# Start-up reordering: regrouping the token gathers and rescheduling expert 1 and 2 preparation around the first steps

A Trainium2 kernel in raw Bass, reviewed for correctness before it was run.

## The reference

~~~python
import numpy as np
import jax
import jax.numpy as jnp
def _softmax(x, axis=-1):
    return jax.nn.softmax(x, axis=axis)
def _gelu(x):
    return jax.nn.gelu(x, approximate=True)
def _silu(x):
    return jax.nn.silu(x)
def _sigmoid(x):
    return jax.nn.sigmoid(x)
def _layernorm(x, axis=-1, eps=1e-05):
    m = jnp.mean(x, axis=axis, keepdims=True)
    v = jnp.var(x, axis=axis, keepdims=True)
    return (x - m) / jnp.sqrt(v + eps)
def _scatter_add(tgt, idx, src, axis=0):
    return tgt.at[idx].add(src)
def _segment_sum(src, seg, n):
    return jax.ops.segment_sum(src, seg, n)
kernel_name = 'mk_flamingo_gated_d1_seqx_r4_e28f19'
def setup_inputs(seed: int=0):
    np.random.seed(seed)
    _w = jnp.asarray
    def _rec_inputs():
        import jax
        import jax.numpy as jnp
        _rk = jax.random.key(seed)
        x = -0.000125 + 0.9999 * jax.random.normal(jax.random.fold_in(_rk, 1), (4, 512, 512), jnp.float32)
        _lenS = 512 - jax.random.randint(jax.random.fold_in(_rk, 7), (4,), 0, max(1, 512 // 4) + 1, jnp.int32)
        _lenS2 = 512 - jax.random.randint(jax.random.fold_in(_rk, 8), (4,), 0, max(1, 512 // 4) + 1, jnp.int32)
        itok_BxS_13_99985 = jax.random.randint(jax.random.fold_in(_rk, 11), (4, 512), 13, 99986, jnp.int32)
        _ctx_2048P = jax.random.normal(jax.random.fold_in(_rk, 12), (4, 16, 512), jnp.float32)
        _ctx_2048c = jax.random.dirichlet(jax.random.fold_in(_rk, 512), 0.3 * jnp.ones((16,), jnp.float32), (4, 512))
        _ctx_2048t = jnp.einsum('bsk,bkd->bsd', _ctx_2048c, _ctx_2048P)
        _ctx_2048t = _ctx_2048t * jax.lax.rsqrt(jnp.mean(jnp.square(_ctx_2048t)) + 1e-12) * 0.953939
        ctx_2048 = 6.82029e-06 + 0.0200006 * (_ctx_2048t + 0.3 * jax.random.normal(jax.random.fold_in(_rk, 612), (4, 512, 512), jnp.float32))
        _g = jax.random.normal(jax.random.fold_in(_rk, 9001), (2, 1), jnp.float32)
        _g = jnp.sign(_g) * jnp.maximum(jnp.abs(_g), 1.0) + (_g == 0) * 1.0
        g_xattn = _g[0]
        g_ffn = _g[1]
        return (x, itok_BxS_13_99985, ctx_2048, g_xattn, g_ffn)
    x, itok_BxS_13_99985, ctx_2048, g_xattn, g_ffn = _rec_inputs()
    def _L0_xattn_setup():
        import jax, jax.numpy as jnp
        import numpy as np
        B, S, D = (4, 1024, 512)
        E = 4
        F = 2048 // E
        VOCAB = 25000
        key = jax.random.key(seed)
        k1, k2, k3, k4, k5 = jax.random.split(key, 5)
        hidden_states = jax.random.normal(k1, (B, S, D), dtype=jnp.float32)
        token_ids = jax.random.randint(k2, (B, S), 0, VOCAB, dtype=jnp.int64)
        Wg = jax.random.normal(k3, (E, F, D), dtype=jnp.float32) * 0.02
        Wu = jax.random.normal(k4, (E, F, D), dtype=jnp.float32) * 0.02
        Wd = jax.random.normal(k5, (E, D, F), dtype=jnp.float32) * 0.02
        return {'hidden_states': hidden_states, 'token_ids': token_ids, 'Wg': Wg, 'Wu': Wu, 'Wd': Wd}
    _L0_xattn_all = _L0_xattn_setup()
    _L0_xattn_in = {k: v for k, v in _L0_xattn_all.items() if k in ()}
    del _L0_xattn_all
    def _L0_ffn_setup():
        import jax, jax.numpy as jnp
        import numpy as np
        B, S, H, I = (1, 64, 512, 1536)
        def _quantized_matmul(x, w, scale):
            wq = w.astype(jnp.float8_e4m3fn).astype(x.dtype)
            y = jnp.einsum('bsi,io->bso', x, wq)
            return y * scale
        key = jax.random.key(seed)
        ks = jax.random.split(key, 7)
        return {'x': jax.random.normal(ks[0], (B, S, H), dtype=jnp.float32), 'gate_w': jax.random.normal(ks[1], (H, I), dtype=jnp.float32) * 0.02, 'up_w': jax.random.normal(ks[2], (H, I), dtype=jnp.float32) * 0.02, 'down_w': jax.random.normal(ks[3], (I, H), dtype=jnp.float32) * 0.02, 'gate_scale': jax.random.uniform(ks[4], (I,), dtype=jnp.float32, minval=0.5, maxval=1.5), 'up_scale': jax.random.uniform(ks[5], (I,), dtype=jnp.float32, minval=0.5, maxval=1.5), 'down_scale': jax.random.uniform(ks[6], (H,), dtype=jnp.float32, minval=0.5, maxval=1.5)}
    _L0_ffn_all = _L0_ffn_setup()
    _L0_ffn_in = {k: v for k, v in _L0_ffn_all.items() if k in ('gate_w', 'up_w', 'down_w', 'gate_scale', 'up_scale', 'down_scale')}
    del _L0_ffn_all
    return {'x': x, 'itok_BxS_13_99985': itok_BxS_13_99985, 'ctx_2048': ctx_2048, 'g_xattn': g_xattn, 'g_ffn': g_ffn, 'L0_ffn_gate_w': _L0_ffn_in['gate_w'], 'L0_ffn_up_w': _L0_ffn_in['up_w'], 'L0_ffn_down_w': _L0_ffn_in['down_w'], 'L0_ffn_gate_scale': _L0_ffn_in['gate_scale'], 'L0_ffn_up_scale': _L0_ffn_in['up_scale'], 'L0_ffn_down_scale': _L0_ffn_in['down_scale']}
def reference(x, itok_BxS_13_99985, ctx_2048, g_xattn, g_ffn, L0_ffn_gate_w, L0_ffn_up_w, L0_ffn_down_w, L0_ffn_gate_scale, L0_ffn_up_scale, L0_ffn_down_scale):
    import jax
    import jax.numpy as jnp
    def _L0_xattn_ref(hidden_states, token_ids, Wg, Wu, Wd):
        import jax, jax.numpy as jnp
        import numpy as np
        B, S, D = (4, 1024, 512)
        E = 4
        F = 2048 // E
        VOCAB = 25000
        tokens_per_expert = VOCAB // E
        tid = jnp.clip(token_ids, 0, VOCAB - 1)
        expert_ids = jnp.minimum(tid // tokens_per_expert, E - 1)
        out = jnp.zeros_like(hidden_states)
        for e in range(E):
            g = jax.nn.silu(jnp.einsum('bsd,fd->bsf', hidden_states, Wg[e]))
            u = jnp.einsum('bsd,fd->bsf', hidden_states, Wu[e])
            y = jnp.einsum('bsf,df->bsd', g * u, Wd[e])
            out = jnp.where((expert_ids == e)[..., None], y, out)
        return out
    def _L0_ffn_ref(x, gate_w, up_w, down_w, gate_scale, up_scale, down_scale):
        import jax, jax.numpy as jnp
        import numpy as np
        B, S, H, I = (1, 64, 512, 1536)
        def _quantized_matmul(x, w, scale):
            wq = w.astype(jnp.float8_e4m3fn).astype(x.dtype)
            y = jnp.einsum('bsi,io->bso', x, wq)
            return y * scale
        gate = jax.nn.silu(_quantized_matmul(x, gate_w, gate_scale))
        up = _quantized_matmul(x, up_w, up_scale)
        fuse = gate * up
        return _quantized_matmul(fuse, down_w, down_scale)
    x = x + jnp.tanh(g_xattn[0]) * _L0_xattn_ref(_layernorm(x, axis=-1), itok_BxS_13_99985, ctx_2048, ctx_2048, ctx_2048)
    x = x + jnp.tanh(g_ffn[0]) * _L0_ffn_ref(_layernorm(x, axis=-1), L0_ffn_gate_w, L0_ffn_up_w, L0_ffn_down_w, L0_ffn_gate_scale, L0_ffn_up_scale, L0_ffn_down_scale)
    return x
_drawn_inputs = setup_inputs
def setup_inputs(seed=0):
    import zlib
    import numpy as np
    out = dict(_drawn_inputs(seed))
    spreads = {}
    factors = {}
    for name, (base, spread) in spreads.items():
        noise = np.random.default_rng([zlib.crc32(name.encode()), seed]).standard_normal(out[name].shape)
        drawn = base * np.exp(spread * noise) if base else spread * noise
        out[name] = jnp.asarray(drawn.astype(out[name].dtype))
    for name, factor in factors.items():
        out[name] = (out[name] * factor).astype(out[name].dtype)
    return out
~~~

## The kernel before

This version passed the check below.

Parts that the change does not touch are left out, as marked.

~~~python
from contextlib import ExitStack
import concourse.bass as bass
from concourse import mybir
F32, F16, BF16, I32 = mybir.dt.float32, mybir.dt.float16, mybir.dt.bfloat16, mybir.dt.int32
ALU = mybir.AluOpType
ACT = mybir.ActivationFunctionType
AX = mybir.AxisListType
RMAX = bass.bass_isa.ReduceOp.max
ds = bass.ds
P = 128
LN_EPS = 1e-5
VOCAB, EXPERTS = 25000, 4
PER_EXPERT = VOCAB // EXPERTS
X_SCALE = 2.0 ** 11
POW2_MASK = 0x7F800000
FP8_STEP = 2.0 ** 20
FP8_FLOOR = FP8_STEP * 2.0 ** -6 * (1 + 2.0 ** -19)
def build(nc, x, token_ids, ctx, g_xattn, g_ffn, gate_w, up_w, down_w, gate_scale, up_scale, down_scale, out):
    B, S, D = x.shape
    TOK = B * S
    TILES = TOK // P
    E = ctx.shape[0]
    KC = D // P
    INNER = gate_w.shape[1]
    IC = INNER // P
    STEPS = TILES + E - 1
    GROUPS = TOK // 512
    TPG = TILES // GROUPS
    SLABS = 3 * IC
    EARLY = 22
    EARLY_NORMS = 18
    MORE_GU = 26
    LAST_DOWN = 32
# ... lines 34 to 36 left out
    ROUNDS = TILES + STATS1_LEAD + STATS2_LAG
# ... lines 38 to 45 left out
    with ExitStack() as stack:
        def sb(name, shape, dt):
            return stack.enter_context(nc.sbuf_tensor(name, shape, dt))
        def sem(name):
            return stack.enter_context(nc.semaphore(name))
# ... lines 51 to 63 left out
        x2n = sb("x2n", [P, D], F32)
        xTh = sb("xTh", [P, KC * P], F16)
        xTl = sb("xTl", [P, KC * P], F16)
        hTh = sb("hTh", [P, KC * P], F16)
        hTl = sb("hTl", [P, KC * P], F16)
# ... lines 69 to 158 left out
        bank = [stack.enter_context(nc.psum_tensor(f"bank{i}", [P, 512], F32)) for i in range(8)]
        Z, HT, XT, Y, X2T, SMALL = bank[0], bank[1], bank[2], bank[3], bank[4], bank[6]
        MT_SECOND = [bank[4], bank[3], bank[5], bank[7]]
        MT_NEXT = [bank[5], bank[7], bank[4]]
        MT_FIRST = [bank[5], bank[7], bank[0], bank[1]]
        ACC = [bank[0], bank[1], bank[2], bank[3]]
        GATE = [bank[5], bank[7]]
        UP = [bank[6], bank[4]]
        M_SUM = 192
# ... lines 168 to 181 left out
        order_done = sem("order_done")
        gathered = [sem(f"gathered{i}") for i in range(5)]
        mask_done = sem("mask_done")
        walk_done = sem("walk_done")
# ... lines 186 to 203 left out
        xT_done = sem("xT_done")
        xhi_done = sem("xhi_done")
        xlo_done = sem("xlo_done")
        z_done = sem("z_done")
        silu_done = sem("silu_done")
# ... lines 209 to 244 left out
        N_CONSTS = 14
# ... lines 246 to 265 left out
        def down_slab(c):
            return EARLY_NORMS + c if c < 2 * KC else LAST_DOWN + c - 2 * KC
        def experts(s, lo, code):
            if lo % 2 == 0:
                return code & 3, (code >> 2) & 3
            return (s - ((code >> 4) & 15)) & 3, code & 3
        def quantised(lo):
            return 0 if lo < 3 or lo >= STEPS else 1 if 6 <= lo < 12 or 14 <= lo < 18 else 2
# ... lines 274 to 325 left out
        def _(pool):
# ... lines 327 to 333 left out
            g.iota(iota_q[:], pattern=[[1, P]], base=0, channel_multiplier=0,
                   allow_small_or_imprecise_dtypes=True).then_inc(consts, 1)
            g.iota(tok_no[:], pattern=[[1, TILES]], base=0, channel_multiplier=TILES,
                   allow_small_or_imprecise_dtypes=True).then_inc(consts, 1)
            g.iota(step128[:], pattern=[[P, STEPS]], base=0, channel_multiplier=0,
                   allow_small_or_imprecise_dtypes=True).then_inc(consts, 1)
            g.iota(step_pos[:], pattern=[[P, STEPS]], base=0, channel_multiplier=1,
                   allow_small_or_imprecise_dtypes=True).then_inc(consts, 1)
            g.memset(cge[:, 0], 0.0).then_inc(consts, 1)
            g.memset(cge[:, E], 1.0).then_inc(consts, 1)
            pool.wait_ge(consts, N_CONSTS - 2)
            g.affine_select(out=ident[:], in_=zero[:], compare_op=ALU.not_equal, fill=1.0, base=0,
                            pattern=[[-1, P]], channel_multiplier=1).then_inc(consts, 1)
            g.affine_select(out=below[:], in_=ones[:], compare_op=ALU.is_gt, fill=0.0, base=0,
                            pattern=[[1, P]], channel_multiplier=-1).then_inc(consts, 1)
            pool.wait_ge(tile_eq_done, 1)
            g.tensor_tensor(tile_tok[:], tile_eq[:], tok_no[:].unsqueeze(2).to_broadcast([P, TILES, TILES]),
                            ALU.mult).then_inc(tile_tok_done, 1)
            pool.wait_ge(order_done, 1)
            def gather(t, done):
                g.indirect_dma_start(out=xs[:, t, :], out_offset=None, in_=x_rows[:],
                                     in_offset=bass.IndirectOffsetOnAxis(ap=order[:, t:t + 1], axis=0)
                                     ).then_inc(done, 16)
            def ln_scalars(r, slot, lo, hi):
                rr = slice(r, r + 1) if isinstance(r, int) else ds(r, 1)
                pool.wait_ge(mv_done, r + 1)
                g.tensor_tensor(ln_tab[:, rr, lo:hi, 0], prep[:, slot:slot + 1, lo:hi, 1], ln_half[:, :, lo:hi],
                                ALU.pow).then_inc(ln_chain, 1)
                pool.wait_ge(ln_chain, r + 1)
                g.tensor_tensor(ln_tab[:, rr, lo:hi, 1], prep[:, slot:slot + 1, lo:hi, 0], ln_tab[:, rr, lo:hi, 0],
                                ALU.mult).then_inc(ln_done, 1)
            def step_scalars(s, tile):
                g.tensor_tensor(step_ln[:, ds(s, 1), :], ln_tab[:, ds(tile, 1), 0, :],
                                mask[:, ds(s, 1)].unsqueeze(2).to_broadcast([P, 1, 2]),
                                ALU.mult).then_inc(step_ln_done, 1)
            def next_scalars(s):
                code = g.value_load(walk[0:1, ds(s, 1)], min_val=0, max_val=4095)
                step_scalars(s + 1, (code >> 4) & 15)
            for t in range(3):
                gather(t, gathered[min(t, 1)])
            ln_scalars(0, 0, 0, 1)
            pool.wait_ge(ln_done, 1)
            pool.wait_ge(mask_done, 1)
            step_scalars(0, 0)
            gather(3, gathered[1])
            for t in range(4, 7):
                gather(t, gathered[2])
            ln_scalars(1, 1, 0, 1)
            pool.wait_ge(ln_done, 2)
            pool.wait_ge(walk_done, 1)
            next_scalars(0)
            ln_scalars(2, 2, 0, 1)
            pool.wait_ge(ln_done, 3)
            next_scalars(1)
            for t in range(7, 10):
                gather(t, gathered[3])
            ln_scalars(3, 3, 0, 1)
            pool.wait_ge(ln_done, 4)
            next_scalars(2)
            for t in range(10, TILES):
                gather(t, gathered[4])
            def round_slab(n, slot):
                pool.wait_ge(big_done, n + 1)
                if not (isinstance(n, int) and n == 0):
                    pool.wait_ge(q_done, n)
                g.tensor_tensor(w_sum[:], ws[:, slot], w_big[:, slot], ALU.add).then_inc(sum_done, 1)
                pool.wait_ge(sum_done, n + 1)
                dst = W8[:, n, :] if isinstance(n, int) else W8[:, ds(n, 1), :].rearrange("p a n -> p (a n)")
                g.tensor_tensor(dst, w_sum[:], w_big[:, slot], ALU.subtract).then_inc(q_done, 1)
            def ffn_norm(i, lo, hi):
                pool.wait_ge(b2_done, i + 1)
                g.tensor_tensor(b_inv[:, lo:hi], b2c[:, lo:hi], mhalf[:, lo:hi], ALU.pow).then_inc(pool_f, 1)
                pool.wait_ge(pool_f, i + 1)
                g.tensor_scalar(f_top[:, lo:hi], b_inv[:, lo:hi], 2.0 ** 15 / 512, None,
                                ALU.mult).then_inc(binv_done, 1)
            def step(s, lo):
                if 1 <= lo < STEPS - 3:
                    pool.wait_ge(ln_done, s + 4)
                    next_scalars(s + 2)
                ln_scalars(s + STATS1_LEAD, lo % 2, 0 if lo + STATS1_LEAD < TILES else 1,
                           2 if lo >= STATS2_LAG else 1)
                slabs = slabs_of(s, lo)
                for i, n in enumerate(slabs):
                    if lo < STEPS - 1 or i == 0:
                        round_slab(n, slot_of(n, lo, i))
            for s in range(6):
                step(s, s)
            with pool.Fori(3, 6) as half:
                step(2 * half, 6)
                step(2 * half + 1, 7)
# ... lines 424 to 445 left out
        def _(act):
            a = nc.scalar
            def squares(e):
# ... lines 449 to 451 left out
                a.activation(junk[:], cs[:, e % 2].rearrange("p r d -> p (r d)"), ACT.Square,
                             accum_out=part_ssq[:, e:e + 1]).then_inc(ssq_done, 1)
            def expert_high(e, chunks, banks):
                act.wait_ge(mscale_done, e + 1)
                for k in chunks:
# ... lines 457 to 466 left out
            def x_high(s):
                act.wait_ge(xT_done, s + 1)
                a.activation(xTh[:], XT[:], ACT.Copy, scale=X_SCALE).then_inc(xhi_done, 1)
            def normalise2(tile):
                act.wait_ge(ln_done, tile + STATS2_LAG + STATS1_LEAD + 1)
                if not (isinstance(tile, int) and tile == 0):
                    act.wait_ge(x2T_done, tile)
                r = tile + STATS1_LEAD + STATS2_LAG
                a.activation(x2n[:], xs_tile(tile), ACT.Identity, scale=ln_col(r, 1, 0),
                             bias=ln_col(r, 1, 1)).then_inc(x2n_done, 1)
            def x2_high(tile, src):
                act.wait_ge(x2T_done, tile + 1)
                a.activation(x2_part(tile, 0), src[:].rearrange("p (k i) -> p k i", k=KC),
                             ACT.Copy, scale=X_SCALE).then_inc(x2hi_done, 1)
            def slab_abs(n, slot, count, before):
                act.wait_ge(w_in[slot], 16 * count)
                if before is not None:
                    act.wait_ge(q_done, before + 1)
                a.activation(w_big[:, slot], ws[:, slot], ACT.Abs, scale=FP8_STEP).then_inc(abs_done, 1)
            def slab_square(n, slot, count):
                act.wait_ge(q_done, n + 1)
                if not (isinstance(count, int) and count < 2):
                    act.wait_ge(norm_done, count - 1)
                w = W8[:, n, :] if isinstance(n, int) else W8[:, ds(n, 1), :].rearrange("p a n -> p (a n)")
                a.activation(sq[:, slot, :], w, ACT.Square).then_inc(sq_done, 1)
            def scale_down(c):
                act.wait_ge(fscale_done, 1 + c // (2 * KC))
                act.wait_ge(q_done, down_slab(c) + 1)
                w = W8[:, down_slab(c), :]
                a.activation(w, w, ACT.Copy, scale=f_inv[:, c:c + 1]).then_inc(scaled, 1)
            squares(0)
            act.wait_ge(params_in, 80)
            a.activation(tgx[:], gx[:], ACT.Tanh).then_inc(tanh_done, 1)
            a.activation(tgf[:], gf[:], ACT.Tanh).then_inc(tanh_done, 1)
            a.activation(warm[:], gx[:], ACT.Silu)
            expert_high(0, range(KC), MT_FIRST)
            squares(1)
            normalise(0, 0)
            x_high(0)
            squares(2)
            act.wait_ge(walk_done, 1)
            def step(s, lo):
                prev, nxt = lo >= 1, lo < STEPS - 1
                code = a.value_load(walk[0:1, ds(s, 1)], min_val=0, max_val=4095)
                e = code & 3
                if prev:
                    act.wait_ge(hT_done, s)
                    if lo >= 2:
                        act.wait_ge(y_done, s - 1)
                    a.activation(hTh[:], HT[:], ACT.Copy).then_inc(hhi_done, 1)
                if lo == 0:
                    expert_high(1, range(KC), MT_SECOND)
                if nxt:
                    act.wait_ge(xT_done, s + 1)
                    if lo >= 2:
                        act.wait_ge(x1_done, s - 1)
                    if lo == 0:
                        act.wait_ge(gathered[1], 48)
                    normalise(s + 1, (code >> 4) & 15)
                for i, n in enumerate(slabs_of(s, lo)):
                    slot = slot_of(n, lo, i)
                    if isinstance(n, int):
                        slab_abs(n, slot, slab_turn(n), slab_before(n))
                    else:
                        slab_abs(n, slot, (n - slot) >> 1, n - 2)
                if 1 <= lo < E - 1:
                    expert_high(lo + 1, range(KC - 1), MT_NEXT)
                act.wait_ge(z_done, s + 1)
                if prev:
                    act.wait_ge(h_done, s)
                a.activation(silu_z[:], Z[:], ACT.Silu, scale=z_scale[:, ds(e, 1)]).then_inc(silu_done, 1)
                if nxt:
                    x_high(s + 1)
                if 1 <= lo < E - 1:
                    expert_high(lo + 1, [KC - 1], MT_NEXT)
                if lo >= X2_LAG:
                    x2_high(s - X2_LAG, X2T)
                for i, n in enumerate(squared_of(s, lo)):
                    slab_square(n, (max(first_slab(lo) - 2, 0) + i) % 2, n)
                if lo + 1 >= X2_LAG:
                    normalise2(s + 1 - X2_LAG)
                if lo == 0:
                    squares(3)
            for s in range(6):
                step(s, s)
            with act.Fori(3, 6) as half:
                step(2 * half, 6)
                step(2 * half + 1, 7)
            step(12, 12)
            step(13, 13)
            with act.Fori(7, 9) as half:
                step(2 * half, 14)
                step(2 * half + 1, 15)
            step(STEPS - 1, STEPS - 1)
            def last_h_high():
                act.wait_ge(hT_done, STEPS)
                act.wait_ge(y_done, STEPS - 1)
                a.activation(hTh[:], HT[:], ACT.Copy).then_inc(hhi_done, 1)
            def gate_silu(g, c):
                act.wait_ge(gate_done, g * IC + c + 1)
                if isinstance(g, int) and g == 0 and c % (2 * KC) == 0:
                    act.wait_ge(fscale_done, 1 + c // (2 * KC))
                if not (isinstance(g, int) and g * IC + c < 2):
                    act.wait_ge(fuse_done, g * IC + c - 1)
                a.activation(sg[:, c % 2, :], GATE[c % 2][:], ACT.Silu,
                             scale=gate_mul[:, c:c + 1]).then_inc(sg_done, 1)
            def fuse_high(g, c):
                act.wait_ge(fuse_done, g * IC + c + 1)
                if not (isinstance(g, int) and g * IC + c < 2 or is_last_unit(g, c)):
                    act.wait_ge(down_done, g * IC + c - 1)
                a.activation(fuse_part(g, c, 0), fuse[:, c % 2, :], ACT.Copy).then_inc(fh_done, 1)
            def late_abs(c):
                for n in range(EARLY + 2 * c, min(EARLY + 2 * c + 2, SLABS)):
                    slab_abs(n, slab_slot(n), slab_turn(n), slab_before(n))
            def late_second(c):
                for i in range(2):
# ... lines 583 to 590 left out
            late_abs(0)
            x2_high(TILES - 3, XT)
            gate_silu(0, 0)
            normalise2(TILES - 2)
            scale_down(0)
            fuse_high(0, 0)
            x2_high(TILES - 2, XT)
            normalise2(TILES - 1)
            scale_down(1)
            gate_silu(0, 1)
            x2_high(TILES - 1, XT)
            fuse_high(0, 1)
            late_abs(1)
# ... lines 604 to 622 left out
        def _(dve):
# ... lines 624 to 629 left out
            mcount = [0]
            def expert_scale(e, between=None):
                c = slice(e, e + 1)
                dve.wait_ge(msum_done, e + 1)
# ... lines 634 to 687 left out
            def copy_order():
                dve.wait_ge(order_mm, 1)
                v.tensor_copy(order[:], SMALL[:, 128:128 + TILES]).then_inc(order_done, 1)
            expert_scale(0, copy_order)
            starts = [base[:, e * TILES:e * TILES + 1] for e in range(1, E)]
            for e in range(1, E):
# ... lines 694 to 718 left out
            v.tensor_scalar(walk_last[:], last_f[:], 4.0, None, ALU.mult).then_inc(walk_done, 1)
            dve.wait_ge(gathered[0], 16)
            v.bn_stats(stats[:, 0, 0, :], xs[:, 0, :]).then_inc(stats_done, 1)
            dve.wait_ge(sort_v, chained[0])
# ... lines 723 to 730 left out
            chained[0] += 1
            dve.wait_ge(aggregated, 1)
            prepare(0, 0, 1)
            dve.wait_ge(sort_v, chained[0])
            v.tensor_tensor(mask[:], cnt3[:], e_of[:], ALU.is_equal).then_inc(mask_done, 1)
            dve.wait_ge(scales_T, 1)
            v.tensor_copy(gs[:], SMALL[:, 160:160 + IC])
            v.tensor_copy(us[:], SMALL[:, 176:176 + IC]).then_inc(scales_done, 1)
            def expert_low(e, chunks, banks):
                dve.wait_ge(mscale_done, e + 1)
                for k in chunks:
                    w = slice((e * KC + k) * 512, (e * KC + k + 1) * 512)
                    dve.wait_ge(mhi_done, KC * e + k + 1)
                    v.scalar_tensor_tensor(out=Ml[:, w], in0=banks[k % len(banks)][:], scalar=m_scale[:, e:e + 1],
                                           in1=Mh[:, w], op0=ALU.mult, op1=ALU.subtract).then_inc(mlo_done, 1)
            def slab_big(n, slot):
                dve.wait_ge(abs_done, n + 1)
                v.tensor_scalar(w_big[:, slot], w_big[:, slot], FP8_FLOOR, None, ALU.max).then_inc(big_done, 1)
            def tile_stats(slot, which, tile):
                return v.bn_stats(stats[:, slot, which, :], xs_tile(tile))
            def aggregate(r, slot, lo, hi):
                dve.wait_ge(stats_done, r + 1)
                if not (isinstance(r, int) and r < STATS1_LEAD):
                    dve.wait_ge(ln_done, r - 1)
                dve.nop(nofuse=True)
                for i in range(lo, hi):
                    ins = v.bn_aggr(mv[:, slot, i, :], stats[:, slot, i, :])
                ins.then_inc(aggregated, 1)
                dve.wait_ge(aggregated, r + 1)
                dve.nop(nofuse=True)
                prepare(slot, lo, hi)
            def x_low(dst, src, high, ready, n):
                dve.wait_ge(ready, n)
                return v.scalar_tensor_tensor(out=dst, in0=src, scalar=X_SCALE, in1=high, op0=ALU.mult,
                                              op1=ALU.subtract)
            def x2_low(tile, src):
                return x_low(x2_part(tile, 1), src[:].rearrange("p (k i) -> p k i", k=KC), x2_part(tile, 0),
                             x2hi_done, tile + 1)
            def h_low(s, lo):
                dve.wait_ge(hhi_done, s + 1)
                if lo >= 1:
                    dve.wait_ge(y_done, s)
                v.tensor_tensor(hTl[:], HT[:], hTh[:], ALU.subtract).then_inc(hlo_done, 1)
            expert_low(0, range(KC), MT_FIRST)
            x_low(xTl[:], XT[:], xTh[:], xhi_done, 1).then_inc(xlo_done, 1)
            dve.wait_ge(gathered[1], 48)
            expert_scale(1)
            tile_stats(1, 0, 1).then_inc(stats_done, 1)
            aggregate(1, 1, 0, 1)
            def add_expert(s, e, tile, xn_reads):
                dve.wait_ge(y_done, s + 1)
                if xn_reads is not None:
                    dve.wait_ge(xn_done, xn_reads)
                row = xs_tile(tile)
                v.scalar_tensor_tensor(out=row, in0=Y[:], scalar=y_scale[:, ds(e, 1)], in1=row,
                                       op0=ALU.mult, op1=ALU.add).then_inc(x1_done, 1)
            fcount, nread = [0], [0]
            def ffn_norms(norms, a0, a1):
                if a0 == 0:
                    dve.wait_ge(scales_done, 1)
                    dve.wait_ge(norm_done, EARLY_NORMS)
                    v.tensor_copy(late_norms[:, 0:2 * KC], SMALL[:, 4 * KC * KC:4 * KC * KC + 2 * KC])
                for a in range(a0, a1):
                    src = norms[:, (a - a0) * 2 * KC * KC:(a - a0 + 1) * 2 * KC * KC]
                    ins = v.tensor_reduce(col_ssq[:, :, a * KC:(a + 1) * KC],
                                          src.rearrange("p (w k j) -> p w j k", w=2, k=KC), AX.X, ALU.add)
                link(ins, norms_read, nread)
                c = slice(a0 * KC, a1 * KC)
                v.tensor_tensor(nn[:, c], col_ssq[:, 0, c], col_ssq[:, 1, c], ALU.mult)
                link(v.tensor_tensor(gu[:, c], gs[:, c], us[:, c], ALU.mult), fchain, fcount)
                link(v.tensor_tensor(gu2[:, c], gu[:, c], gu[:, c], ALU.mult), fchain, fcount)
                link(v.tensor_tensor(b2[:, c], nn[:, c], gu2[:, c], ALU.mult), fchain, fcount)
                v.tensor_scalar(b2c[:, c], b2[:, c], 1e-30, 1e38, ALU.max, ALU.min).then_inc(b2_done, 1)
            def ffn_scales(i, a0, a1):
                c = slice(a0 * KC, a1 * KC)
                dve.wait_ge(binv_done, i + 1)
                link(v.tensor_scalar(f_scale[:, c].bitcast(I32), f_top[:, c].bitcast(I32), POW2_MASK, None,
                                     ALU.bitwise_and), fchain, fcount)
                v.tensor_scalar(gate_mul[:, c], gs[:, c], 1.0 / X_SCALE, None, ALU.mult)
                link(v.tensor_scalar(up_mul0[:, c], us[:, c], 1.0 / X_SCALE, None, ALU.mult), fchain, fcount)
                v.tensor_tensor(up_mul[:, c], up_mul0[:, c], f_scale[:, c], ALU.mult)
                v.reciprocal(f_inv[:, c], f_scale[:, c]).then_inc(fscale_done, 1)
            def round_stats(s, lo):
                if lo == 0:
                    dve.wait_ge(gathered[2], 48)
                if lo == 3:
                    dve.wait_ge(gathered[3], 48)
                if lo == 6:
                    dve.wait_ge(gathered[4], 96)
                first, last = (0 if lo + STATS1_LEAD < TILES else 1), (2 if lo >= STATS2_LAG else 1)
                slot = lo % 2
                if first == 0:
                    ins = tile_stats(slot, 0, s + STATS1_LEAD)
                if last == 2:
                    dve.wait_ge(x1_done, s - 1)
                    ins = tile_stats(slot, 1, s - STATS2_LAG)
                ins.then_inc(stats_done, 1)
                aggregate(s + STATS1_LEAD, slot, first, last)
            def product_h(s, lo, e):
                dve.wait_ge(silu_done, s + 1)
                if lo >= 1:
                    dve.wait_ge(hT_done, s)
                v.scalar_tensor_tensor(out=h[:], in0=Z[:], scalar=h_scale[:, ds(e, 1)], in1=silu_z[:],
                                       op0=ALU.mult, op1=ALU.mult).then_inc(h_done, 1)
            def first_step(code):
                expert_low(1, range(KC), MT_SECOND)
                tile_stats(2, 0, 2).then_inc(stats_done, 1)
                aggregate(2, 2, 0, 1)
                product_h(0, 0, code & 3)
                x_low(xTl[:], XT[:], xTh[:], xhi_done, 2).then_inc(xlo_done, 1)
                h_low(0, 0)
                expert_scale(2)
                tile_stats(3, 0, 3).then_inc(stats_done, 1)
                aggregate(3, 3, 0, 1)
                dve.wait_ge(tanh_done, 2)
                v.tensor_scalar(tgx24[:], tgx[:], 2.0 ** 24, None, ALU.mult).then_inc(gates_done, 1)
                dve.wait_ge(gates_done, 1)
                expert_y_scale(0)
                expert_y_scale(1)
            def step(s, lo, code):
                if lo == 0:
                    return first_step(code)
                prev, nxt = lo >= 1, lo < STEPS - 1
                e, e_prev = experts(s, lo, code)
                tile_prev = (code >> 8) & 15 if lo % 2 == 0 else (s - 1 - e_prev) & 15
                if lo >= 2:
                    h_low(s - 1, lo - 1)
                if lo in (2, 3):
                    round_stats(2 * lo - 4, 2 * lo - 4)
                if lo >= 3:
                    round_stats(s, lo)
                for i, n in enumerate(slabs_of(s, lo)):
                    slab_big(n, slot_of(n, lo, i))
                if lo + 1 < E:
                    expert_y_scale(lo + 1)
                    expert_low(lo + 1, range(KC - 1), MT_NEXT)
                product_h(s, lo, e)
                if nxt:
                    x_low(xTl[:], XT[:], xTh[:], xhi_done, s + 2).then_inc(xlo_done, 1)
                if lo + 1 < E:
                    expert_low(lo + 1, [KC - 1], MT_NEXT)
                if lo >= X2_LAG:
                    x2_low(s - X2_LAG, X2T).then_inc(x2lo_done, 1)
                if lo == STEPS - 1:
                    ffn_norms(SMALL, 0, 2)
                if prev:
                    add_expert(s - 1, e_prev, tile_prev, s + 2 if nxt else None)
                if lo + 2 < E:
                    expert_scale(lo + 2)
                if lo == 2:
                    round_stats(1, 1)
                if lo == 4:
                    v.tensor_scalar(dsb[:], dsc[:], tgf[:, 0:1], None, ALU.mult).then_inc(gates_done, 1)
            def two_steps(half, lo):
                code = v.value_load(walk[0:1, ds(2 * half, 1)], min_val=0, max_val=4095)
                step(2 * half, lo, code)
                if lo < STEPS - 1:
                    step(2 * half + 1, lo + 1, code)
            for half in range(3):
                two_steps(half, 2 * half)
# ... lines 891 to 917 left out
            def unit_low(g, c):
# ... lines 919 to 922 left out
                v.tensor_tensor(fuse_part(g, c, 1), fuse[:, c % 2, :], fuse_part(g, c, 0),
                                ALU.subtract).then_inc(fl_done, 1)
            x2_low(TILES - 3, XT).then_inc(x2lo_done, 1)
            late_slabs(0)
            unit_fuse(0, 0)
# ... lines 928 to 931 left out
            unit_low(0, 0)
            x2_low(TILES - 2, XT).then_inc(x2lo_done, 1)
            unit_fuse(0, 1)
            x2_low(TILES - 1, XT).then_inc(acc_free, TPG)
            unit_low(0, 1)
            late_slabs(1)
# ... lines 938 to 970 left out
        def _(pe):
# ... lines 972 to 983 left out
            t_.matmul(SMALL[:, 64:128], ones[:], onehot[:], start=True, stop=True).then_inc(counts_done, 1)
            def expert_turn(e, chunks, banks):
                pe.wait_ge(ctx_in[e % 2], 16 * (e // 2 + 1))
                for k in chunks:
# ... lines 988 to 999 left out
            def expert_sum(e):
# ... lines 1001 to 1006 left out
                t_.matmul(dst, ones32[:], part_ssq[:, e:e + 1], start=True,
                          stop=True).then_inc(msum_done, 1)
            keep_warm(XT, 22)
            expert_turn(0, range(KC - 1), MT_FIRST)
            expert_sum(0)
            pe.wait_ge(tile_tok_done, 1)
            pe.wait_ge(rank_read, 1)
            for c in range(TILES):
                if c % (TILES // 2) == 0:
                    pe.wait_ge(row_hot_done, c // (TILES // 2) + 1)
                ins = t_.matmul(SMALL[:, 128:128 + TILES], row_hot[:, c, :], tile_tok[:, c, :],
                                start=(c == 0), stop=(c == TILES - 1))
            ins.then_inc(order_mm, 1)
            pe.wait_ge(params_in, 80)
            pe.wait_ge(order_done, 1)
            t_.matmul(SMALL[:, 160:160 + IC], gs_rows[:], ident[0:IC, 0:IC], is_transpose=True, start=True, stop=True)
            t_.matmul(SMALL[:, 176:176 + IC], us_rows[:], ident[0:IC, 0:IC], is_transpose=True, start=True,
                      stop=True).then_inc(scales_T, 1)
            expert_turn(0, [KC - 1], MT_FIRST)
            expert_turn(1, range(KC // 2), MT_SECOND)
            keep_warm(XT, 36)
            expert_turn(1, range(KC // 2, KC), MT_SECOND)
            expert_sum(1)
            pe.wait_ge(xn_done, 1)
            transpose4(XT, xn, xT_done)
            pe.wait_ge(walk_done, 1)
            def product(dst, e, high, low, done):
                n = 0
                for k in range(KC):
                    mh = Mh[:, ds(e * (KC * 512) + k * 512, 512)]
                    ml = Ml[:, ds(e * (KC * 512) + k * 512, 512)]
                    for lhs, rhs in ((high, mh), (high, ml), (low, mh)):
                        ins = t_.matmul(dst[:], lhs[:, k * P:(k + 1) * P], rhs, start=(n == 0), stop=(n == 3 * KC - 1))
                        n += 1
                ins.then_inc(done, 1)
            def turn_h(s):
                pe.wait_ge(h_done, s + 1)
                transpose4(HT, h, hT_done)
            def turn_x2(tile, dst):
                pe.wait_ge(x2n_done, tile + 1)
                if not (isinstance(tile, int) and tile == 0):
                    pe.wait_ge(x2lo_done, tile)
                transpose4(dst, x2n, x2T_done)
            def product_y(s, e):
                pe.wait_ge(hlo_done, s + 1)
                if not (isinstance(s, int) and s == 0):
                    pe.wait_ge(x1_done, s)
                product(Y, e, hTh, hTl, y_done)
            def step(s, lo, code):
                e, e_prev = experts(s, lo, code)
                if lo == 1:
                    expert_turn(lo + 1, range(KC - 1), MT_NEXT)
                if lo >= 1:
                    if lo >= 2:
                        pe.wait_ge(hlo_done, s - 1)
                    turn_h(s - 1)
                if 2 <= lo < E - 1:
                    expert_turn(lo + 1, range(KC - 1), MT_NEXT)
                pe.wait_ge(mlo_done, KC * (min(lo, E - 1) + 1))
                if lo == 0:
                    keep_warm(Z, 12)
                pe.wait_ge(xlo_done, s + 1)
                product(Z, e, xTh, xTl, z_done)
                if lo < STEPS - 1:
                    pe.wait_ge(xn_done, s + 2)
                    transpose4(XT, xn, xT_done)
                if lo == 2:
                    expert_turn(lo + 1, [KC - 1], MT_NEXT)
                if lo >= X2_LAG:
                    turn_x2(s - X2_LAG, X2T)
                if lo >= 1:
                    product_y(s - 1, e_prev)
                if lo == 1:
                    expert_turn(lo + 1, [KC - 1], MT_NEXT)
                for i, n in enumerate(squared_of(s, lo)):
                    norms(n, n, (max(first_slab(lo) - 2, 0) + i) % 2, SMALL, KC * n)
                if lo + 2 < E:
                    expert_sum(lo + 2)
            def norms(n, count, slot, dst, col):
                pe.wait_ge(sq_done, count + 1)
                if isinstance(n, int) and n == 0:
                    pe.wait_ge(mscale_done, E)
                for j in range(KC):
                    out_col = dst[:, col + j:col + j + 1] if isinstance(col, int) else dst[:, ds(col + j, 1)]
                    ins = t_.matmul(out_col, sq[:, slot, j * P:(j + 1) * P], ones[:, 0:1], start=True, stop=True)
                ins.then_inc(norm_done, 1)
            def two_steps(half, lo):
                code = t_.value_load(walk[0:1, ds(2 * half, 1)], min_val=0, max_val=4095)
                step(2 * half, lo, code)
                if lo < STEPS - 1:
                    step(2 * half + 1, lo + 1, code)
            for half in range(3):
                two_steps(half, 2 * half)
            with pe.Fori(3, 6) as half:
                two_steps(half, 6)
            two_steps(6, 12)
            with pe.Fori(7, 9) as half:
                two_steps(half, 14)
            two_steps(STEPS // 2, STEPS - 1)
            def late_norms_of(c):
                pe.wait_ge(sg_done, c)
                for i in range(2):
                    norms(MORE_GU + 2 * (c - 5) + i, EARLY_NORMS + 2 * (c - 5) + i, i, GATE[(c + 1) % 2], i * KC)
            def gate_up(g, c):
                a, j = c // KC, c % KC
                if isinstance(g, int) and g == 0 and 6 <= c < 9:
                    pe.wait_ge(norm_read, c - 5)
                for dst, first, free, done in ((GATE, 0, sg_done, gate_done), (UP, KC, fuse_done, up_done)):
# ... lines 1115 to 1127 left out
            def down(g, c):
# ... lines 1129 to 1137 left out
                ins.then_inc(down_done, 1)
            code = t_.value_load(walk_last[0:1, 0:1], min_val=0, max_val=4095)
            pe.wait_ge(hlo_done, STEPS - 1)
            turn_h(STEPS - 1)
            pe.wait_ge(xlo_done, STEPS)
            turn_x2(TILES - 3, XT)
            pe.wait_ge(norms_read, 1)
            gate_up(0, 0)
            product_y(STEPS - 1, (code >> 2) & 3)
            turn_x2(TILES - 2, XT)
            gate_up(0, 1)
            turn_x2(TILES - 1, XT)
            gate_up(0, 2)
            down(0, 0)
# ... lines 1152 to 1181 left out
_INS = ["x", "itok_BxS_13_99985", "ctx_2048", "g_xattn", "g_ffn", "L0_ffn_gate_w", "L0_ffn_up_w", "L0_ffn_down_w",
        "L0_ffn_gate_scale", "L0_ffn_up_scale", "L0_ffn_down_scale"]
def kernel(**inputs):
# ... lines 1185 to 1189 left out
    for name in _INS:
        a = np.ascontiguousarray(inputs[name])
        arrays["in_" + name] = a
        args.append(nc.dram_tensor("in_" + name, a.shape, mybir.dt.from_np(a.dtype), kind="ExternalInput").ap())
    args.append(nc.dram_tensor("out_0", inputs["x"].shape, mybir.dt.float32, kind="ExternalOutput").ap())
# ... lines 1195 to 1198 left out
~~~

## The change

The change shortens the path to the first expert products. The second gather group now covers only tiles 1 and 2, so tile 1's statistics need not wait for tile 3, which joins the next group. Only chunk 0 of expert 1's high and low split stays ahead of the first SiLU and `product_h`; the other chunks follow. On the tensor engine, expert 2's first transposes move behind the step 1 product `Z`.

~~~diff
--- before.py
+++ after.py
@@ -374,10 +374,9 @@
             ln_scalars(0, 0, 0, 1)
             pool.wait_ge(ln_done, 1)
             pool.wait_ge(mask_done, 1)
             step_scalars(0, 0)
-            gather(3, gathered[1])
-            for t in range(4, 7):
+            for t in range(3, 7):
                 gather(t, gathered[2])
             ln_scalars(1, 1, 0, 1)
             pool.wait_ge(ln_done, 2)
             pool.wait_ge(walk_done, 1)
@@ -514,9 +513,9 @@
                     if lo >= 2:
                         act.wait_ge(y_done, s - 1)
                     a.activation(hTh[:], HT[:], ACT.Copy).then_inc(hhi_done, 1)
                 if lo == 0:
-                    expert_high(1, range(KC), MT_SECOND)
+                    expert_high(1, [0], MT_SECOND)
                 if nxt:
                     act.wait_ge(xT_done, s + 1)
                     if lo >= 2:
                         act.wait_ge(x1_done, s - 1)
@@ -534,8 +533,10 @@
                 act.wait_ge(z_done, s + 1)
                 if prev:
                     act.wait_ge(h_done, s)
                 a.activation(silu_z[:], Z[:], ACT.Silu, scale=z_scale[:, ds(e, 1)]).then_inc(silu_done, 1)
+                if lo == 0:
+                    expert_high(1, range(1, KC), MT_SECOND)
                 if nxt:
                     x_high(s + 1)
                 if 1 <= lo < E - 1:
                     expert_high(lo + 1, [KC - 1], MT_NEXT)
@@ -771,13 +772,13 @@
                 if lo >= 1:
                     dve.wait_ge(y_done, s)
                 v.tensor_tensor(hTl[:], HT[:], hTh[:], ALU.subtract).then_inc(hlo_done, 1)
             expert_low(0, range(KC), MT_FIRST)
-            x_low(xTl[:], XT[:], xTh[:], xhi_done, 1).then_inc(xlo_done, 1)
-            dve.wait_ge(gathered[1], 48)
-            expert_scale(1)
+            dve.wait_ge(gathered[1], 32)
             tile_stats(1, 0, 1).then_inc(stats_done, 1)
             aggregate(1, 1, 0, 1)
+            x_low(xTl[:], XT[:], xTh[:], xhi_done, 1).then_inc(xlo_done, 1)
+            expert_scale(1)
             def add_expert(s, e, tile, xn_reads):
                 dve.wait_ge(y_done, s + 1)
                 if xn_reads is not None:
                     dve.wait_ge(xn_done, xn_reads)
@@ -810,10 +811,8 @@
                 link(v.tensor_scalar(up_mul0[:, c], us[:, c], 1.0 / X_SCALE, None, ALU.mult), fchain, fcount)
                 v.tensor_tensor(up_mul[:, c], up_mul0[:, c], f_scale[:, c], ALU.mult)
                 v.reciprocal(f_inv[:, c], f_scale[:, c]).then_inc(fscale_done, 1)
             def round_stats(s, lo):
-                if lo == 0:
-                    dve.wait_ge(gathered[2], 48)
                 if lo == 3:
                     dve.wait_ge(gathered[3], 48)
                 if lo == 6:
                     dve.wait_ge(gathered[4], 96)
@@ -832,15 +831,17 @@
                     dve.wait_ge(hT_done, s)
                 v.scalar_tensor_tensor(out=h[:], in0=Z[:], scalar=h_scale[:, ds(e, 1)], in1=silu_z[:],
                                        op0=ALU.mult, op1=ALU.mult).then_inc(h_done, 1)
             def first_step(code):
-                expert_low(1, range(KC), MT_SECOND)
+                expert_low(1, [0], MT_SECOND)
+                product_h(0, 0, code & 3)
+                expert_low(1, range(1, KC), MT_SECOND)
+                x_low(xTl[:], XT[:], xTh[:], xhi_done, 2).then_inc(xlo_done, 1)
                 tile_stats(2, 0, 2).then_inc(stats_done, 1)
                 aggregate(2, 2, 0, 1)
-                product_h(0, 0, code & 3)
-                x_low(xTl[:], XT[:], xTh[:], xhi_done, 2).then_inc(xlo_done, 1)
                 h_low(0, 0)
                 expert_scale(2)
+                dve.wait_ge(gathered[2], 64)
                 tile_stats(3, 0, 3).then_inc(stats_done, 1)
                 aggregate(3, 3, 0, 1)
                 dve.wait_ge(tanh_done, 2)
                 v.tensor_scalar(tgx24[:], tgx[:], 2.0 ** 24, None, ALU.mult).then_inc(gates_done, 1)
@@ -1053,10 +1054,8 @@
                     pe.wait_ge(x1_done, s)
                 product(Y, e, hTh, hTl, y_done)
             def step(s, lo, code):
                 e, e_prev = experts(s, lo, code)
-                if lo == 1:
-                    expert_turn(lo + 1, range(KC - 1), MT_NEXT)
                 if lo >= 1:
                     if lo >= 2:
                         pe.wait_ge(hlo_done, s - 1)
                     turn_h(s - 1)
@@ -1066,8 +1065,10 @@
                 if lo == 0:
                     keep_warm(Z, 12)
                 pe.wait_ge(xlo_done, s + 1)
                 product(Z, e, xTh, xTl, z_done)
+                if lo == 1:
+                    expert_turn(lo + 1, range(KC - 1), MT_NEXT)
                 if lo < STEPS - 1:
                     pe.wait_ge(xn_done, s + 2)
                     transpose4(XT, xn, xT_done)
                 if lo == 2:
~~~

## The check

The check is the build for the chip, then a run in the instruction-level simulator with its race detector on. The run must end, and the outputs must be finite and agree with the reference within bounds. The ways it can end:

A. it passes
B. a data race: two accesses to the same memory (SBUF, PSUM or DRAM) that nothing orders, a PSUM bank conflict among them
C. a semaphore race: a wait that different increments can meet, or an increment or clear that is not ordered with a wait and can change what the wait sees
D. deadlock or hang: instructions wait on each other for ever, whether the build finds the cycle, the simulator stops, or the run times out
E. NaN or inf turns up in an output or on the way
F. wrong values: finite, but they differ from the reference by more than the check allows
G. a read of memory that was never written or still holds another tile's data, or an access out of bounds
H. the build refuses the kernel: no space, an operand or instruction that the hardware rules do not allow, or a check of the builder such as low-precision accumulation
I. the chip stops the program with an error

## The review, before the run

**Gather semaphores (highest risk).** `gather` adds 16 per call. `for t in range(3): gather(t, gathered[min(t, 1)])` gives `gathered[0]` one gather (16) and `gathered[1]` two, for tiles 1 and 2 (32). The old `gather(3, gathered[1])` brought the latter to 48. Now `for t in range(3, 7)` sends tiles 3 to 6 to `gathered[2]`, which ends at 64. Groups 3 and 4 stay at 48 and 96.

Waits against those totals:
- Vector, prologue: `dve.wait_ge(gathered[1], 32)`. This matches.
- Vector, `first_step`: `dve.wait_ge(gathered[2], 64)` before `tile_stats(3, 0, 3)`. This matches, and it covers tiles 4 to 6, so removing the `lo == 0` wait from `round_stats` is sound.
- Vector, `lo == 3` at 48 and `lo == 6` at 96. Both are unchanged and met.
- Scalar, `step`, `lo == 0`: `act.wait_ge(gathered[1], 48)`. The diff does not touch this line. It lies between the hunk that ends at the `x1_done` wait and the hunk that begins at the `z_done` wait, and the line offset is -1 on both sides.

No shown code other than the gathers increments `gathered[1]`. Its final value is 32, so the scalar wait for 48 can never be met. It runs unconditionally at s = 0.

**What stalls behind it.** The scalar queue is in order.
- `normalise(1, ...)` never runs, so `xn_done` stays at 1.
- The tensor engine finishes `product(Z, ...)` for step 0, then waits at `pe.wait_ge(xn_done, s + 2)`, that is 2.
- The step 0 SiLU sits behind the same scalar wait, so `silu_done` stays at 0. The vector engine stops in `product_h(0, ...)` at `dve.wait_ge(silu_done, s + 1)`.
- The pool gets through `ln_scalars(1, ...)`, then waits for `mv_done` 3. That needs `aggregate(2, 2, 0, 1)`, which now follows `product_h`.

None of these engines can raise `gathered[1]`, so the program cannot end.

**Could something else fail earlier?**
- Prologue statistics: `tile_stats(1, 0, 1)` follows the 32 wait, which covers every increment of that semaphore. `aggregate(1, ...)` waits for `stats_done` 2. Moving it ahead of `x_low` and `expert_scale(1)` shares no buffer with them. Safe.
- `x_low` still waits for `xhi_done` 1 before reading `XT` and `xTh`. Safe.
- `expert_high(1, [0])` then `range(1, KC)` keeps chunk order, so `mhi_done` still counts 5, 6, 7, 8, and `expert_low` waits for `KC * e + k + 1`. Safe.
- Step 0's `Z` uses bank 0, and `mlo_done >= 4` shows that expert 0's chunks have left it. MT_SECOND uses banks 4, 3, 5 and 7, so late evacuation does not meet `Z`, `HT` (bank 1) or `XT` (bank 2).
- `Y` in bank 3 is first written in step 1, after `mlo_done >= 8`. Safe.
- The moved `expert_turn(2, ...)` writes banks 5, 7 and 4 after that same wait, so expert 1's chunks have been read. The scalar and vector consumers want its output only later in step 1. No new cycle appears.
- With the scalar wait at 32, `first_step` would flow: `x_low` needs `xhi_done` 2, which needs `xn_done` 2, and the scalar engine would reach that before `z_done`.
- Shapes, dtypes and arithmetic are unchanged. Only order and thresholds move, so the build has no new operand to refuse.

**Least trusted place:** `act.wait_ge(gathered[1], 48)` in the scalar `step`, the consumer left at the old total while its semaphore's group shrank to two gathers. The Trainium skill's hang-debugging page lists an unsatisfiable semaphore wait among the usual causes of a kernel hang, and this is one.

Chances: A 2%, B 2%, C 1%, D 93%, E 0.5%, F 0.5%, G 0.5%, H 0.4%, I 0.1%.

Forecast: D

## The result

The version deadlocked.

~~~text
DeadlockException: Deadlock detected!
simulate(): machine quiescent with 15 timeline(s) still parked — deadlock:
  core 0 I-211: parked on SemWait { wait: SyncWait { sync_type: semaphore, id: 139, ant_name: Some("mv_done"), wait_mode: sem_ge_imm, wait_value: Some(3), wait_reg: None }, receive_overhead_ns: 35 }
  core 0 I-213: parked on DeviceAcquire { device: Engine { engine: Pool, component: WAIT_STAGE }, role: OTHER, parts: DeviceParts { mask: 65535, mode: 0 } }
  core 0 I-216: parked on DeviceAcquire { device: Engine { engine: Pool, component: WAIT_STAGE }, role: OTHER, parts: DeviceParts { mask: 65535, mode: 0 } }
  core 0 I-2357: parked on SemWait { wait: SyncWait { sync_type: semaphore, id: 148, ant_name: Some("silu_done"), wait_mode: sem_ge_imm, wait_value: Some(1), wait_reg: None }, receive_overhead_ns: 11 }
  core 0 I-3991: parked on DeviceAcquire { device: Engine { engine: PE, component: WAIT_STAGE }, role: OTHER, parts: DeviceParts { mask: 65535, mode: 0 } }
  core 0 I-3991: parked on SemWait { wait: SyncWait { sync_type: semaphore, id: 143, ant_name: Some("xn_done"), wait_mode: sem_ge_imm, wait_value: Some(2), wait_reg: None }, receive_overhead_ns: 29 }
  core 0 I-3992: parked on DeviceAcquire { device: Engine { engine: PE, component: WAIT_STAGE }, role: OTHER, parts: DeviceParts { mask: 65535, mode: 0 } }
  core 0 I-3993: parked on DeviceAcquire { device: Engine { engine: PE, component: WAIT_STAGE }, role: OTHER, parts: DeviceParts { mask: 65535, mode: 0 } }
  core 0 I-3994: parked on DeviceAcquire { device: Engine { engine: PE, component: WAIT_STAGE }, role: OTHER, parts: DeviceParts { mask: 65535, mode: 0 } }
  core 0 I-3996: parked on DeviceAcquire { device: Engine { engine: PE, component: WAIT_STAGE }, role: OTHER, parts: DeviceParts { mask: 65535, mode: 0 } }
  core 0 I-71: parked on SemWait { wait: SyncWait { sync_type: semaphore, id: 161, ant_name: Some("sum_done"), wait_mode: sem_ge_imm, wait_value: Some(1), wait_reg: None }, receive_overhead_ns: 0 }
  core 0 I-965: parked on SemWait { wait: SyncWait { sync_type: semaphore, id: 120, ant_name: Some("gathered1"), wait_mode: sem_ge_imm, wait_value: Some(48), wait_reg: None }, receive_overhead_ns: 4 }
  The program has branches, so an instruction said to be still to come may never run.
  Core 0: ACT is stuck at I-965 (EventSemaphore, just after kernel.py:457): gathered1 (Sem120) is 32 and must be >= 48. Everything found on this core that adds to it has run; PL I-164 (DMACopy, kernel.py:354) is the last in program order.
[cut]
~~~

## The repair

A later version passed the same check. Against the failing version:

~~~diff
--- before.py
+++ after.py
@@ -514,19 +514,19 @@
                         act.wait_ge(y_done, s - 1)
                     a.activation(hTh[:], HT[:], ACT.Copy).then_inc(hhi_done, 1)
                 if lo == 0:
                     expert_high(1, [0], MT_SECOND)
                 if nxt:
                     act.wait_ge(xT_done, s + 1)
                     if lo >= 2:
                         act.wait_ge(x1_done, s - 1)
                     if lo == 0:
-                        act.wait_ge(gathered[1], 48)
+                        act.wait_ge(gathered[1], 32)
                     normalise(s + 1, (code >> 4) & 15)
                 for i, n in enumerate(slabs_of(s, lo)):
                     slot = slot_of(n, lo, i)
                     if isinstance(n, int):
                         slab_abs(n, slot, slab_turn(n), slab_before(n))
                     else:
                         slab_abs(n, slot, (n - slot) >> 1, n - 2)
                 if 1 <= lo < E - 1:
                     expert_high(lo + 1, range(KC - 1), MT_NEXT)
~~~

## Why

The fault is a wait left at an old total after the group behind its semaphore shrank.

**Arithmetic.** `gather` adds 16 to the semaphore it is given. The prologue loop `for t in range(3): gather(t, gathered[min(t, 1)])` sends tile 0 to `gathered[0]` and tiles 1 and 2 to `gathered[1]`, which makes 32. Before the change, `gather(3, gathered[1])` made it 48. The change folds tile 3 into `for t in range(3, 7): gather(t, gathered[2])`, so `gathered[1]` ends at 32 and `gathered[2]` at 64. The vector waits follow: `dve.wait_ge(gathered[1], 32)` and `dve.wait_ge(gathered[2], 64)`. The scalar engine's `act.wait_ge(gathered[1], 48)`, in `step` under `if lo == 0:`, does not. The tool reports exactly this: "gathered1 (Sem120) is 32 and must be >= 48. Everything found on this core that adds to it has run".

**Code order, then who waits.**
- Scalar: `act.wait_ge(gathered[1], 48)` precedes `normalise(s + 1, ...)`, which precedes the `z_done` wait and the SiLU that raises `silu_done`.
- Tensor: in step 0, `product(Z, ...)` precedes `pe.wait_ge(xn_done, s + 2)`.
- Vector: in `first_step`, `expert_low(1, [0], MT_SECOND)` precedes `product_h`, which precedes `aggregate(2, 2, 0, 1)`.
- Pool: `next_scalars(0)` precedes `ln_scalars(2, 2, 0, 1)`, which precedes every `round_slab`.

The scalar engine's wait is the root, and nothing remains that could release it. Behind it, tensor waits for `xn_done` 2, vector for `silu_done` 1, and pool for `mv_done` 3. All three values are in the message. The `sum_done` 1 waiter fits as well: the only shown increment is in `round_slab`, behind the parked pool. There is no circular dependency at the root. A count cannot be reached, and the other engines pile up behind it.

**The repair.** The single line changed to `act.wait_ge(gathered[1], 32)` removes the fault. It is a cure. 32 is every increment of that semaphore, so the wait still means that tiles 1 and 2 have landed. Tile 3 is not needed there: the pool scales the tile of step 1 in `next_scalars(0)` after only `ln_done` 2, so that tile is 0 or 1. A later read of tile 3 on the scalar engine at s = 2 stands behind `act.wait_ge(x1_done, s - 1)`. The vector engine raises that count only after its wait for 64 in `first_step`. The repaired version passed with the race detector on.

The split of `expert_high` and `expert_low` for expert 1, the moved `expert_turn` for expert 2, the new place of `x_low`, and the dropped `lo == 0` wait in `round_stats` have nothing to do with the hang. The repair leaves them as they were.

Putting `gather(3, gathered[1])` back would also meet the 48. It would leave `gathered[2]` at 48 against the new wait for 64, so that wait would have to go back to 48. The vector wait for 32 on `gathered[1]` would also have to go back to 48: with three gathers on one semaphore, a count of 32 does not show which tiles have landed, as the Trainium skill's page on DMA bandwidth and descriptors states for intermediate values (not run).

The evidence does not settle which engine holds the `sum_done` wait, whose code is left out, nor what the cut part of the message lists. No run shows whether the reordering saves time.

## On a chip

It would hang on a chip too: a semaphore that ends at 32 never satisfies a wait for 48, so the scalar engine stops and the others follow until the run times out. This rests on the code's counts and on the Trainium skill's page on debugging hangs, which names unsatisfiable semaphore waits among the causes; no chip run is shown.

## The review in hindsight

The review was right in letter and cause. The deciding step was to total each gather group after the change and then visit every wait on it, on every engine, including lines outside the diff: "`act.wait_ge(gathered[1], 48)`. The diff does not touch this line." It placed that line between two hunks whose offset is unchanged, which showed that no hunk could have edited it.

The predicted pile-up matched the report: `xn_done` 2 on the tensor engine, `silu_done` 1 on the vector engine and `mv_done` 3 on the pool.

One passage is loose. On the case with the wait at 32 it says "`x_low` needs `xhi_done` 2, which needs `xn_done` 2, and the scalar engine would reach that before `z_done`". `normalise`, which raises `xn_done`, does come before the `z_done` wait. `x_high(s + 1)`, which raises `xhi_done`, comes after it and after the SiLU. The conclusion that the step flows still holds, as the repaired run shows.

It also left out why tile 3 is safe for the scalar engine once 32 is the threshold. That protection comes through `x1_done`.

## What to carry to other kernels

When a change moves a DMA from one semaphore's group to another, recompute the final value of both semaphores and search every engine's code for waits on either, not only the lines in the diff. A threshold above the final total can never be met, and the report can then list other engines parked on other semaphores. Start from the waiter whose increments have all run. When lowering a threshold, check that the smaller group still covers the data read next, and find what orders the data that moved out of it.
